# Axial attention, state-space block and MLP over a 64 by 64 grid

A Trainium2 kernel in raw Bass, and a series of changes to it. Each change is traced through the code, then its result is given.

The kernel runs rotary attention along both axes of a 64 by 64 grid with 64 channels, then a state-space block and a small MLP, each fed by a layer norm. Every engine has its own unrolled program in one block, and explicit semaphores are the only order between engines. The eight PSUM banks are split into `ring` (three), `score` (two), `p_turn` (two) and `oz` (one); ring uses are counted by `ring_at`, `ring_filled` and `drained`. In each of the 16 attention units the tensor engine forms scores, the vector engine subtracts the row maximum, the scalar engine takes the exponential, and the tensor engine transposes the result into `PT` and multiplies it with `v_bd` into `oz`. The 41 state-space steps then reuse the same banks and much of the same SBUF under other names.

## The inputs

The reference program's inputs, by name, type and shape:

~~~text
x: float32 [1, 64, 64, 64]
L0_conv_sin_i: float32 [1, 64, 16]
L0_conv_cos_i: float32 [1, 64, 16]
L0_conv_sin_j: float32 [1, 64, 16]
L0_conv_cos_j: float32 [1, 64, 16]
L0_conv_gia: float32 [64]
L0_conv_bia: float32 [64]
L0_conv_gib: float32 [64]
L0_conv_bib: float32 [64]
L0_conv_Wq_i: float32 [64, 64]
L0_conv_Wkv_i: float32 [64, 128]
L0_conv_Wo_i: float32 [64, 64]
L0_conv_bo_i: float32 [64]
L0_conv_gja: float32 [64]
L0_conv_bja: float32 [64]
L0_conv_gjb: float32 [64]
L0_conv_bjb: float32 [64]
L0_conv_Wq_j: float32 [64, 64]
L0_conv_Wkv_j: float32 [64, 128]
L0_conv_Wo_j: float32 [64, 64]
L0_conv_bo_j: float32 [64]
L1_conv_ln1_w: float32 [64]
L1_conv_ln1_b: float32 [64]
L1_conv_in_proj_w: float32 [328, 64]
L1_conv_conv_w: float32 [192, 4]
L1_conv_conv_b: float32 [192]
L1_conv_dt_bias: float32 [8]
L1_conv_A_log: float32 [8]
L1_conv_D_param: float32 [8]
L1_conv_ssm_norm_w: float32 [128]
L1_conv_out_proj_w: float32 [64, 128]
L1_conv_ff_g: float32 [64]
L1_conv_ff_v: float32 [64, 64]
L1_conv_ff_b: float32 [64]
L1_conv_ln2_w: float32 [64]
L1_conv_ln2_b: float32 [64]
L1_conv_fc1_g: float32 [64]
L1_conv_fc1_v: float32 [64, 64]
L1_conv_fc1_b: float32 [64]
L1_conv_fc2_g: float32 [64]
L1_conv_fc2_v: float32 [64, 64]
L1_conv_fc2_b: float32 [64]
~~~

## The kernel

This version passes the check below. Parts that the changes do not touch are left out, as marked.

~~~python
from contextlib import ExitStack
import numpy as np
import concourse.bass as bass
from concourse import mybir
F32 = mybir.dt.float32
ALU = mybir.AluOpType
ACT = mybir.ActivationFunctionType
AX = mybir.AxisListType.X
P = 128
GRID = 64
DIM = 64
HEADS, HD = 4, 16
SSM_H, SSM_P, STATE = 8, 16, 32
INNER = SSM_H * SSM_P
LN_EPS = 1e-5
TILES = GRID // 2
CT = 8
CHUNKS = TILES // CT
CW = CT * GRID
ATT_CHUNKS = 2 * CHUNKS
UNITS = 2 * ATT_CHUNKS
ATT_STEPS = 26
CONSTS = dict(ident=P, swap_sign=1, head_mask=2, v_mask=2 * HD, tri=GRID, tri_quarter=GRID,
              later=P, ident2=GRID, mean_bd=P, sp_mask=2)
PARAMS = dict(wqkv_j=3 * DIM, cos_j=GRID, sin_j=GRID, wqkv_i=3 * DIM, wo_j=P, wo_i=P,
# ... lines 26 to 28 left out
COLS = dict(ga_j=1, ba_j=1, gb_j=1, bb_j=1, ga_i=1, ba_i=1, gb_i=1, bb_i=1, bo_j=1, bo_i=1, ln1_w=1,
# ... lines 30 to 36 left out
FOLD_STEP = 4
XT_STEP = (16, 17, 18, 20)
UT_STEP = (18, 19, 20, 22)
XP_STEP = (19, 19, 20, 20, 21, 21, 22, 22)
# ... lines 41 to 62 left out
GROUPS = ((0, 8), (8, 16), (16, 24), (24, 28), (28, 32))
SQUARE_STEP = (20, 22, 27, 31, 33)
PROJ_STEP = (22, 24, 29, 32, 34)
NORM_STEP = (25, 27, 32, 35, 37)
MLP_STEPS = ((28, 29, 30), (28, 30, 31), (36, 37, 38), (37, 38, 39), (38, 39, 40))
TAIL_STEP = 33
SSM_STEPS = 41
LAPS = 3
SOFTPLUS_STEP = 8
DT_STEP = 23
DT_PARTS = ((0, 2 * len(XP_STEP)), (2 * len(XP_STEP), TILES))
# ... lines 74 to 108 left out
def build(nc, x, consts, params, cols, out):
# ... lines 110 to 123 left out
    turned = nc.dram_tensor("attention_j_turned", (GRID, GRID, DIM), F32, kind="Internal").ap()
    turned_w = turned.rearrange("i (m g a k) c -> a m g i k c", m=2, g=CHUNKS, a=2)
    turned_r = turned.rearrange("(u t i) j c -> t i j u c", t=2, i=2)
    with ExitStack() as ctx:
        def sb(name, shape, where=ctx):
            return where.enter_context(nc.sbuf_tensor(name, shape, F32))
        def sem(name):
            return ctx.enter_context(nc.semaphore(name))
        ring = ctx.enter_context(nc.psum_tensor("ring", [P, 3 * CW], F32))
        score = ctx.enter_context(nc.psum_tensor("score", [P, 2 * CW], F32))
        p_turn = ctx.enter_context(nc.psum_tensor("p_turn", [P, 2 * CW], F32))
        oz = ctx.enter_context(nc.psum_tensor("oz", [P, CW], F32))
        RING = [ring[:, CW * b:CW * b + CW] for b in range(3)]
        SCORE, PT = ([t[:, CW * b:CW * b + CW] for b in range(2)] for t in (score, p_turn))
        OUT, OUT_Z = oz[:, 0:CW // 2], oz[:, CW // 2:CW]
        DEC, YT = (SCORE[0], SCORE[1], oz[:, :]), PT
        GB = (RING[2][:, 0:4 * GRID], RING[2][:, 4 * GRID:8 * GRID])
        def bank_of(r):
            tail = (RING[ring_side[tail_at]], RING[ring_side[tail_at + 1]]) + DEC
            return RING[ring_side[r]] if r < tail_at else tail[(r - tail_at) % len(tail)]
# ... lines 144 to 146 left out
        def cst(name):
            return c_sb[:, co[name][0]:co[name][1]]
        def par(name):
            return p_sb[:, po[name][0]:po[name][1]]
        def col(name, a=0, b=P):
            return l_sb[a:b, lo[name][0]:lo[name][1]]
# ... lines 153 to 221 left out
        ssm.close()
        dt_tmp = y_t[:, 0, 0:3, :].rearrange("p a n -> p (a n)")[:, 0:5 * TILES * SSM_H].rearrange("p (k n) -> p k n", k=5)
        xth = [ap.rearrange("p (t n) -> p t n", t=4) for ap in (y_t[:, 1, 0, :], y_t[:, 0, 3, :])]
        y_sq = y_t[:, 0, 0:2, :]
        y_n, y_o = y_t[:, 0, 2, :], y_t[:, 0, 3, :]
        flat_back = [back[:, 4 * k:4 * k + 4, :].rearrange("p u n -> p (u n)") for k in range(4)]
        h_t, f_1 = flat_back[0:2], flat_back[2:4]
        rms_r, z_th, f_2, rms_l = y_t[:, 1, 0, :], y_t[:, 1, 1:3, :], y_t[:, 1, 1:3, :], y_t[:, 1, 3, :]
        ident_in = sem("ident_in")
        consts_in = sem("consts_in")
        params_in = sem("params_in")
        cols_in = sem("cols_in")
        turned_out = sem("turned_out")
        out_done = sem("out_done")
        eps_set = sem("eps_set")
        v_zeroed = sem("v_zeroed")
        sin_signed = sem("sin_signed")
        late_in = sem("late_in")
        mid_in = sem("mid_in")
        w_scaled = sem("w_scaled")
        bias_made = sem("bias_made")
        bias_here = sem("bias_here")
        taps_ready = sem("taps_ready")
        out_scaled = sem("out_scaled")
        out_folded = sem("out_folded")
        w_out_ready = sem("w_out_ready")
        nrm_sq = sem("nrm_sq")
        nrm_sum = sem("nrm_sum")
        nrm_log = sem("nrm_log")
        nrm_rs = sem("nrm_rs")
        nrm_ready = sem("nrm_ready")
        a_exped = sem("a_exped")
# ... lines 254 to 266 left out
        rotated = sem("rotated")
        k_swapped = sem("k_swapped")
        q_swapped = sem("q_swapped")
        q_ready = sem("q_ready")
# ... lines 271 to 335 left out
        def filled(eng, use):
            r = ring_at[use]
            eng.wait_ge(ring_filled, r + 1)
            return bank_of(r)
        def drained(eng, use):
            kind, g = use
            signal, count = {
                "xr": (xn_ready, g + 1), "v": (v_copied, g + 1), "k": (rotated, 4 * g + 2), "q": (rotated, 4 * g + 4),
                "vt": (v_ready, 2 * g + 2), "wo": (wo_biased, g + 1), "yt": (y_turned, g + 1),
                "xt": (x1_ready, g + 1), "ut": (u2_ready, g + 1), "bc": (bc_biased, g + 1),
                "z0": (z_ready, 2 * g + 1), "z1": (z_ready, 2 * g + 2), "xp": (dtv_ready, g + 1),
                "ms": (rms_logged, g + 1), "op": (y_normed, g + 1), "yo": (z1_ready, g + 1),
                "ht": (h_ready, g + 1), "f1": (f1_ready, g + 1), "f2": (f2_ready, g + 1),
                "fo": (o_added, g + 1), "fold": (w_out_ready, 1)}[kind]
            eng.wait_ge(signal, count)
# ... lines 351 to 354 left out
        def x_rows_of(a):
            return back[:, 4 * a:4 * a + 4, :].rearrange("p u n -> p (u n)")
        def x_tiles(first, end):
            return x_tok[:, first // 2:end // 2, :].rearrange("p u n -> p (u n)")
        def in_chunk(o):
            return slice(GRID * (GROUPS[o][0] % CT), GRID * (GROUPS[o][0] % CT + GROUPS[o][1] - GROUPS[o][0]))
        def side(o):
            return min(o, 1) if o != 2 else 0
        def tiled(ap):
            return ap.rearrange("p (t j) -> p t j", j=GRID)
        def x_of(layer, q):
            return x_tok[:, 4 * q:4 * q + 4, :].rearrange("p u n -> p (u n)")
        def groups(ap):
            return ap.rearrange("p (a c) -> p a c", c=DIM)
# ... lines 369 to 373 left out
        def pair_of(use):
            return score if use == ("q", 0) else ring
        def middle(use):
            return pair_of(use)[:, CW // 2:3 * CW // 2]
        def half_of(use, r):
            return pair_of(use)[:, CW // 2 * (r + 1):CW // 2 * (r + 2)]
        def in_order(d, ap):
            if d == 0:
                return ap
            return ap.rearrange("p (s r j) -> p r s j", r=2, j=GRID // 2)
        def as_made(d, ap):
            if d == 0:
                return ap
            return ap.rearrange("p (r s j) -> p r s j", r=2, j=GRID // 2)
        def table_of(d, ap):
            return wide(ap) if d == 0 else ap.rearrange("p (t j) -> p t j", j=GRID)
        def wide(ap, n=CT):
            return ap.unsqueeze(1).broadcast_to([ap.shape[0], n, ap.shape[1]])
        def deep(ap, n):
            return ap.unsqueeze(2).broadcast_to([ap.shape[0], ap.shape[1], n])
        HALVES = [(tau, ip) for tau in range(2) for ip in range(2)]
        def part_of(tile, q, tau, ip):
            return tile[64 * tau:64 * tau + 64, 4 * q:4 * q + 4, DIM * ip:DIM * ip + DIM]
# ... lines 397 to 402 left out
        def _(sp):
            first, late = po["wqkv_i"][0], po["cos_i"][0]
            for a in range(CHUNKS):
                sp.dma_start(x_rows_of(a)[0:64, :], x_rows[0, :, CW * a:CW * a + CW]).then_inc(xa_in[a], 16)
                if a == 0:
                    sp.dma_start(p_sb[:, :first], params[:, :first]).then_inc(params_in, 16)
                    sp.dma_start(l_sb[:, :], cols).then_inc(cols_in, 16)
            sp.dma_start(p_sb[:, first:late], params[:, first:late]).then_inc(mid_in, 16)
            sp.dma_start(p_sb[:, late:], params[:, late:]).then_inc(late_in, 16)
            def swap(g, slot):
                sp.wait_ge(rotated, 4 * g + 2 * slot + 2)
                if g >= 1:
                    sp.wait_ge((k_added, q_ready)[slot], g)
                for odd in range(2):
                    sp.dma_start(rot_swap[odd:P:2, slot, :], rot_sin[1 - odd:P:2, slot, :]).then_inc((k_swapped, q_swapped)[slot], 16)
            for g in range(CHUNKS):
                swap(g, 0)
                swap(g, 1)
            for q in range(CHUNKS):
                for tau, ip in HALVES:
                    sp.dma_start(part_of(x_tok, q, tau, ip), x_v[tau, ip, :, 4 * q:4 * q + 4]).then_inc(x_in, 16)
            for g in range(CHUNKS):
                swap(CHUNKS + g, 0)
                sp.wait_ge(y_turned, g + 1)
                for a in range(2):
                    for m in range(2):
                        sp.dma_start(turned_w[a, m, g],
                                     y_tok[64 * a:64 * a + 64, g, :].rearrange("p (k m c) -> p k m c", k=4, m=2)[:, :, m, :])\
                            .then_inc(turned_out, 16)
                swap(CHUNKS + g, 1)
            sp.wait_ge(turned_out, 64 * CHUNKS)
            for q in range(CHUNKS):
                for tau, ip in HALVES:
                    sp.dma_start(part_of(back, q, tau, ip), turned_r[tau, ip, :, 4 * q:4 * q + 4]).then_inc(back_in[q], 16)
            sp.wait_ge(u_starts, 3)
            for q in range(CHUNKS):
                sp.wait_ge(u2_ready, q + 1)
                for dst, half, shift in ((ut_a, 1, 1), (ut_b, 0, 2), (ut_b, 1, 3)):
                    for m in range(2):
                        src = u2[64 * m:64 * m + 64, q, :].rearrange("p (t j) -> p t j", j=GRID)
                        sp.dma_start(dst[64 * half:64 * half + 64, CT * q:CT * q + CT, m, shift:GRID],
                                     src[:, :, 0:GRID - shift]).then_inc(ut_in[q], 16)
            for o in range(len(GROUPS)):
                sp.wait_ge(o_added, o + 1)
                store(sp, o, 0)
                if o < CHUNKS - 2:
                    store(sp, o, 1)
            sp.wait_ge(out_done, 64 * len(GROUPS))
        @block.tensor
        def _(pe):
            def mm(dst, lhsT, rhs, start=True, stop=True):
                return pe.matmul(dst, lhsT, rhs, start=start, stop=stop, skip_group_check=True)
            def turn(dst, src, n=4):
                for k in range(n):
                    last = pe.transpose(dst[:, P * k:P * k + P], src[:, P * k:P * k + P], cst("ident"))
                return last
            pe.wait_ge(cols_in, 16)
            pe.wait_ge(params_in, 16)
            def biases(d):
                for k, which in enumerate(("ba", "bb", "bb")):
                    for m in range(2):
                        rows = slice(64 * m, 64 * m + 64)
                        last = mm(oz[rows, 3 * d + k:3 * d + k + 1], par("wqkv_" + "ji"[d])[rows, DIM * k:DIM * k + DIM],
                                  col(which + "_" + "ji"[d])[rows, :])
                last.then_inc(bias_made, 1)
            biases(0)
            pe.wait_ge(ident_in, 16)
            def take(use):
                r = ring_at[use]
                tail = 2 + len(DEC)
                if r >= tail_at + tail:
                    drained(pe, order[r - tail])
                elif r >= tail_at + 2:
                    pe.wait_ge(dec_exped, TILES)
                else:
                    for held in ring_before[r]:
                        drained(pe, held)
                return bank_of(r)
            def att_use(use):
                kind, g = use
                if kind in ("xt", "ut", "xp"):
                    ssm_use(use)
                    return
                dst = take(use)
                d, c = divmod(g, CHUNKS)
                if kind in ("q", "k", "v"):
                    at = DIM * ("q", "k", "v").index(kind)
                    pe.wait_ge(w_scaled, 2 * d + 2)
                    if d == 0:
                        pe.wait_ge(xn_ready, c + 1)
                    else:
                        pe.wait_ge(xi_ready, CHUNKS)
                    for r in range(2):
                        for a in range(2):
                            last = mm(half_of(use, r)[64 * a:64 * a + 64, :], w_att[d][64 * r:64 * r + 64, at:at + DIM],
                                      xn_cols(d, c, r, a))
                elif kind == "xr":
                    pe.wait_ge(ln_done, g + 1)
                    last = turn(dst, xhat[:, g % 2, :])
                elif kind == "vt":
                    pe.wait_ge(v_copied, g + 1)
                    last = turn(dst, v_sb[:, :])
                elif kind == "wo":
                    pe.wait_ge(o_ready, 2 * g + 2)
                    pe.wait_ge(mid_in, 16)
                    last = mm(dst[:, :], par("wo_j" if d == 0 else "wo_i"), o_t[:, g % 2, :])
                elif kind == "yt":
                    pe.wait_ge(y_ready, g + 1)
                    for u in range(2):
                        for k in range(2):
                            last = pe.transpose(dst[:, P * (2 * k + u):P * (2 * k + u) + P],
                                                y_t[:, 0, g, P * (2 * u + k):P * (2 * u + k) + P], cst("ident"))
                elif kind == "fold":
                    pe.wait_ge(out_scaled, 1)
                    for hh in range(2):
                        last = mm(dst[:, DIM * hh:DIM * hh + DIM], w_ops[:, P * hh:P * hh + P], par("ff_vt"))
                last.then_inc(ring_filled, 1)
            def ssm_use(use):
# ... lines 521 to 550 left out
                elif kind == "ms":
# ... lines 552 to 556 left out
                    for hh in range(1 if c < CHUNKS - 1 else 2):
                        last = mm(dst[:, 0:w.stop - w.start], cst("mean_bd"), y_sq[:, hh, w], start=hh == 0,
                                  stop=c < CHUNKS - 1 or hh == 1)
                elif kind == "op":
                    w = in_chunk(c)
                    pe.wait_ge(gated, GROUPS[c][1] // 4)
                    for hh in range(2):
                        last = mm(dst[:, 0:w.stop - w.start], w_ofd[:, hh, :, :].rearrange("p s c -> p (s c)"),
                                  y_g[:, GROUPS[c][0] // CT, hh, :, :].rearrange("p t j -> p (t j)")[:, w], start=hh == 0, stop=hh == 1)
                elif kind == "yo":
# ... lines 567 to 571 left out
                elif kind == "f1":
                    w = in_chunk(c)
                    pe.wait_ge(h_ready, c + 1)
                    last = mm(dst[:, 0:w.stop - w.start], par("fc1_vt"), h_t[side(c)][:, w])
                elif kind == "f2":
                    w = in_chunk(c)
                    pe.wait_ge(f1_ready, c + 1)
                    last = mm(dst[:, 0:w.stop - w.start], par("fc2_vt"), f_1[side(c)][:, w])
                elif kind == "fo":
                    pe.wait_ge(f2_ready, c + 1)
                    last = turn(dst, f_2[:, side(c), in_chunk(c)], (GROUPS[c][1] - GROUPS[c][0]) // 2)
                last.then_inc(ring_filled, 1)
            for use in att_steps[-1]:
                att_use(use)
                if use == ("vt", 0):
                    pe.wait_ge(mid_in, 16)
                    biases(1)
            pe.wait_ge(consts_in, 16)
            for n in range(ATT_STEPS):
                if n < UNITS:
                    g, u = divmod(n, 2)
                    if u == 0:
                        pe.wait_ge(q_ready, g + 1)
                        pe.wait_ge(k_ready, 2 * g + 2)
                    if n >= 1:
                        pe.wait_ge(s_centred, n)
                    for k in range(2):
                        for m in range(2):
                            at = CW // 2 * u + P * k + GRID * m
                            for a in range(2):
                                for hp in range(2):
                                    rows = slice(64 * a + 32 * hp, 64 * a + 32 * hp + 32)
                                    dst = SCORE[hp][64 * a:64 * a + 64, 256 * k:256 * k + 256]
                                    last = mm(dst.rearrange("p (r m j) -> p m r j", r=2, m=2)[:, m], q_rot[rows, g % 2, at:at + GRID],
                                              k_bd[rows, g % 2, :, at:at + GRID])
                    last.then_inc(scored, 1)
                for use in att_slots[n][0]:
                    att_use(use)
                if 1 <= n <= UNITS:
                    e = n - 1
                    pe.wait_ge(exped, e + 1)
                    for hp in range(2):
                        if e >= 1:
                            pe.wait_ge(p_copied, 2 * e + hp - 1)
                        turn(PT[hp], prob[:, e % 2, 4 * hp:4 * hp + 4, :].rearrange("p k n -> p (k n)")).then_inc(p_turned, 1)
                for use in att_slots[n][1]:
                    att_use(use)
                if 1 <= n <= UNITS:
                    e = n - 1
                    g, u = divmod(e, 2)
                    pe.wait_ge(p_copied, 2 * e + 2)
                    if u == 0:
                        pe.wait_ge(v_ready, 2 * g + 2)
                    if e >= 1:
                        pe.wait_ge(o_ready, e)
                    else:
                        pe.wait_ge(bias_here, 2)
                    pts = prob_t[:, e % 2, :, :].rearrange("p (hp k r) n -> p hp r k n", hp=2, k=2)
                    for k in range(2):
                        for a in range(2):
                            for h in range(HEADS):
                                mm(OUT[32 * h:32 * h + 32, P * k + GRID * a:P * k + GRID * a + GRID],
                                   v_bd[:, g % 2, 16 * u + 8 * k + 4 * a + h, :], pts[:, h // 2, h % 2, k, GRID * a:GRID * a + GRID])
                    for h in range(HEADS):
                        last = mm(OUT_Z[32 * h:32 * h + 32, :], cst("v_mask"), pts[:, h // 2, h % 2, :, :])
                    last.then_inc(av_done, 1)
                for use in att_slots[n][2]:
                    att_use(use)
            for use in ssm_before:
                ssm_use(use)
            for m in range(SSM_STEPS):
                if m < TILES:
                    pe.wait_ge(a_masked, m + 1)
                    if m >= LAPS:
                        pe.wait_ge(dec_exped, m - LAPS + 1)
                    mm(DEC[m % LAPS][:, :], cst("later"), a_msk[:, m % LAPS, :, :].rearrange("p h t -> p (h t)"))\
                        .then_inc(decayed, 1)
                e = m - 2
                if 0 <= e < TILES:
# ... lines 651 to 693 left out
        def ln_shape(m):
            n = ln_tiles(m)[1] - ln_tiles(m)[0]
            return n, GRID * n
        def ln_vector_a(v, m):
            ln_mean(v, m)
            ln_centre(v, m)
        def ln_source(m):
            return x_tiles(*ln_tiles(m)) if m >= CHUNKS else x_rows_of(m)
        def ln_mean(v, m):
            src = ln_source(m)
            n, w = ln_shape(m)
            v.tensor_reduce(ln_s[:, m, 0:n], groups(src), AX, ALU.add).then_inc(ln_sum, 1)
            v.wait_ge(ln_sum, m + 1)
            v.tensor_scalar(ln_n[:, m, 0:n], ln_s[:, m, 0:n], -1.0 / DIM, None, ALU.mult).then_inc(ln_negmean, 1)
        def ln_centre(v, m):
            src = ln_source(m)
            n, w = ln_shape(m)
            v.wait_ge(ln_negmean, m + 1)
            v.tensor_tensor(groups(cen[:, m % 2, 0:w]), groups(src), deep(ln_n[:, m, 0:n], DIM), ALU.add).then_inc(ln_centred, 1)
        def ln_scalar_a(a, m):
            n, w = ln_shape(m)
# ... lines 715 to 717 left out
            a.activation(sqr[:, m % 2, 0:w], cen[:, m % 2, 0:w], ACT.Square).then_inc(ln_squared, 1)
        def ln_vector_b(v, m):
            n, w = ln_shape(m)
            v.wait_ge(ln_squared, m + 1)
            v.tensor_reduce(ln_v[:, m, 0:n], groups(sqr[:, m % 2, 0:w]), AX, ALU.add).then_inc(ln_var, 1)
        def ln_scalar_b(a, m):
            n, w = ln_shape(m)
            a.wait_ge(ln_var, m + 1)
            a.activation(ln_l[:, m, 0:n], ln_v[:, m, 0:n], ACT.Ln, bias=eps_col[:, 0:1], scale=1.0 / DIM).then_inc(ln_log, 1)
            a.wait_ge(ln_log, m + 1)
            a.activation(ln_r[:, m, 0:n], ln_l[:, m, 0:n], ACT.Exp, scale=-0.5).then_inc(ln_rstd, 1)
        def ln_vector_c(v, m):
            n, w = ln_shape(m)
            v.wait_ge(ln_rstd, m + 1)
            if m >= 2:
                wait_ln_turned(v, m - 2)
            v.tensor_tensor(groups(xhat[:, m % 2, 0:w]), groups(cen[:, m % 2, 0:w]), deep(ln_r[:, m, 0:n], DIM), ALU.mult)\
                .then_inc(ln_done, 1)
        def k_sum(engine, g):
            d = g // CHUNKS
            engine.wait_ge(k_swapped, 32 * g + 32)
            engine.wait_ge(rotated, 4 * g + 2)
            engine.tensor_tensor(in_order(d, k_rot[:, :]), as_made(d, rot_cos[:, 0, :]), as_made(d, rot_swap[:, 0, :]), ALU.add)\
                .then_inc(k_added, 1)
        def q_sum(engine, g):
            d = g // CHUNKS
            engine.wait_ge(q_swapped, 32 * g + 32)
            engine.wait_ge(rotated, 4 * g + 4)
            engine.tensor_tensor(in_order(d, q_rot[:, g % 2, :]), as_made(d, rot_cos[:, 1, :]), as_made(d, rot_swap[:, 1, :]), ALU.add)\
                .then_inc(q_ready, 1)
        def k_mask(engine, g, r):
            engine.tensor_scalar(k_bd[:, g % 2, r, :], k_rot[:, :], cst("head_mask")[:, r:r + 1], None, ALU.mult).then_inc(k_ready, 1)
        @block.vector
        def _(v):
            v.memset(eps_col[:, 0:1], LN_EPS)
            v.memset(eps_col[:, 1:2], 4 * LN_EPS)
            v.memset(eps_col[:, 2:3], 0.0).then_inc(eps_set, 1)
            v.wait_ge(xa_in[0], 32)
            ln_vector_a(v, 0)
            v.wait_ge(xa_in[1], 32)
            ln_mean(v, 1)
            ln_vector_b(v, 0)
            ln_centre(v, 1)
            ln_vector_c(v, 0)
            v.wait_ge(bias_made, 1)
            v.tensor_copy(b_att[:, 0:3], oz[:, 0:3]).then_inc(bias_here, 1)
            v.wait_ge(sin_signed, 1)
            v.wait_ge(bias_here, 1)
            v.wait_ge(consts_in, 16)
            v.wait_ge(params_in, 16)
            def late_weights():
                v.wait_ge(late_in, 16)
                v.wait_ge(cols_in, 16)
                v.tensor_tensor(w_ops[:, :], par("w_out"), par("norm_w"), ALU.mult).then_inc(out_scaled, 1)
                for k, n in enumerate(("ff", "fc1", "fc2")):
                    v.tensor_tensor(nrm_q[:, k, :], par(f"{n}_v"), par(f"{n}_v"), ALU.mult).then_inc(nrm_sq, 1)
                v.wait_ge(nrm_sq, 3)
                v.tensor_reduce(nrm_s[:, :], nrm_q[:, :, :], AX, ALU.add).then_inc(nrm_sum, 1)
                v.tensor_scalar(d_half[:, :], par("d_par"), 0.5, None, ALU.mult).then_inc(d_ready, 1)
                v.tensor_tensor(w_xdt[:, 0:INNER], par("w_xbc")[:, 0:INNER], par("tap_a")[:, 0:INNER], ALU.mult).then_inc(taps_ready, 1)
# ... lines 778 to 781 left out
            def late_scales():
# ... lines 783 to 787 left out
                v.wait_ge(d_ready, 1)
                v.tensor_tensor(d_ident[:, :, :], wide(cst("ident2"), SSM_H), deep(d_half[:, :], GRID), ALU.mult)\
                    .then_inc(d_ident_ready, 1)
            def dt_slices(part):
                cols_of = slice(SSM_H * DT_PARTS[part][0], SSM_H * DT_PARTS[part][1])
                return [dt_tmp[:, k, cols_of] for k in range(5)], [dt_fin[:, k, cols_of] for k in range(2)]
            def softplus_a(part):
                T, F = dt_slices(part)
                v.wait_ge(dtv_ready, DT_PARTS[part][1] // 2)
                v.scalar_tensor_tensor(T[1], T[0], -1.0, T[0], ALU.mult, ALU.max).then_inc(dt_chain, 1)
            def softplus_b(part):
                T, F = dt_slices(part)
                v.wait_ge(dt_act, 3 * part + 1)
                v.tensor_scalar(F[1], F[0], 1.0, None, ALU.add).then_inc(dt_chain, 1)
                v.wait_ge(dt_chain, 6 * part + 2)
                v.scalar_tensor_tensor(T[3], F[1], -1.0, F[0], ALU.add, ALU.subtract).then_inc(dt_chain, 1)
            def softplus_c(part):
                T, F = dt_slices(part)
# ... lines 806 to 808 left out
                v.wait_ge(dt_chain, 6 * part + 4)
                v.tensor_tensor(T[2], T[2], T[3], ALU.subtract).then_inc(dt_chain, 1)
                v.wait_ge(dt_chain, 6 * part + 5)
                v.scalar_tensor_tensor(T[1], T[0], 0.0, T[2], ALU.max, ALU.add).then_inc(dt_chain, 1)
                v.wait_ge(dt_chain, 6 * part + 6)
                v.wait_ge(a_ready, 1)
# ... lines 815 to 817 left out
            def xp_use(n):
                src = filled(v, ("xp", n))[:, 0:2 * (INNER + SSM_H)].rearrange("p (t w) -> p t w", t=2)
                v.wait_ge(y_turned, CHUNKS)
                v.tensor_tensor(xv[:, 2 * n:2 * n + 2, :], src[:, :, 0:INNER], wide(par("conv_bx"), 2), ALU.add).then_inc(xv_ready, 1)
                v.tensor_tensor(dt_tmp[:, 0, 2 * SSM_H * n:2 * SSM_H * (n + 1)].rearrange("p (t h) -> p t h", t=2),
                                src[:, :, INNER:INNER + SSM_H], wide(par("dt_bias"), 2), ALU.add).then_inc(dtv_ready, 1)
            def att_use(use):
                kind, g = use
                if kind in ("k", "q"):
                    slot = ("k", "q").index(kind)
                    filled(v, use)
                    d = g // CHUNKS
                    if g >= 1:
                        v.wait_ge((k_added, q_ready)[slot], g)
                        v.wait_ge((k_swapped, q_swapped)[slot], 32 * g)
                    if d == 1:
                        v.wait_ge(sin_signed, 2)
                        v.wait_ge(late_in, 16)
                    bias = b_att[:, 3 * d + 1 - slot:3 * d + 2 - slot]
                    for dst, table in ((rot_cos, par("cos_" + "ji"[d])), (rot_sin, sin_s[d][:, :])):
                        v.scalar_tensor_tensor(dst[:, slot, :].rearrange("p (t j) -> p t j", j=GRID),
                                               middle(use).rearrange("p (t j) -> p t j", j=GRID), bias, table_of(d, table),
                                               ALU.add, ALU.mult).then_inc(rotated, 1)
                elif kind == "xt":
                    src = filled(v, use)
                    v.wait_ge(x_halved, g + 1)
                    v.scalar_tensor_tensor(x_of(0, g), src[:, :], 0.5, flat_back[g], ALU.mult, ALU.add).then_inc(x1_ready, 1)
                    v.wait_ge(x1_ready, g + 1)
                    ln_vector_a(v, CHUNKS + g)
                elif kind == "xp":
                    xp_use(g)
                elif kind == "fold":
                    src = filled(v, use)
                    for hh in range(2):
                        for s in range(2):
                            last = v.tensor_scalar(w_ofd[:, hh, s, :], src[:, DIM * hh:DIM * hh + DIM],
                                                   cst("sp_mask")[:, s:s + 1], None, ALU.mult)
                    last.then_inc(w_out_ready, 1)
            for use in att_steps[-1]:
                att_use(use)
                if use == ("q", 0):
                    ln_vector_b(v, 1)
                    ln_vector_c(v, 1)
                    v.wait_ge(xa_in[2], 32)
                    ln_vector_a(v, 2)
                    k_sum(v, 0)
                    v.wait_ge(k_added, 1)
                    k_mask(v, 0, 1)
                    q_sum(v, 0)
                    v.wait_ge(bias_made, 2)
                    v.tensor_copy(b_att[:, 3:6], oz[:, 3:6]).then_inc(bias_here, 1)
            for n in range(ATT_STEPS):
                if n == FOLD_STEP - 1:
                    late_weights()
                if n == FOLD_STEP + 1:
                    late_scales()
                if n < UNITS:
                    v.wait_ge(scored, n + 1)
                    sc = score[:, :].rearrange("p (h j) -> p h j", j=GRID)
                    v.tensor_reduce(s_max[:, n % 2, :], sc, AX, ALU.max).then_inc(s_maxed, 1)
                e = n - 2
                if 0 <= e < UNITS:
                    g, u = divmod(e, 2)
                    v.wait_ge(z_inverted, e + 1)
                    if u == 0 and g >= 2:
                        filled(v, ("wo", g - 2))
                    v.tensor_tensor(o_t[:, g % 2, CW // 2 * u:CW // 2 * (u + 1)], OUT, z_inv[:, e % 2, :], ALU.mult).then_inc(o_ready, 1)
                if n < UNITS:
                    v.wait_ge(s_maxed, n + 1)
                    if n >= 2:
                        v.wait_ge(exped, n - 1)
                    v.tensor_tensor(s_cen[:, n % 2, :, :], sc, deep(s_max[:, n % 2, :], GRID), ALU.subtract)\
                        .then_inc(s_centred, 1)
                if n == 1:
                    ln_vector_b(v, 3)
                for use in att_steps[n]:
                    if use[0] in ("k", "q"):
                        att_use(use)
                    if use == ("q", 1):
                        ln_vector_c(v, 3)
                if n == 0:
                    ln_vector_b(v, 2)
                    ln_vector_c(v, 2)
                    v.wait_ge(xa_in[3], 32)
                    ln_vector_a(v, 3)
                g, odd = divmod(n, 2)
                if odd and 0 <= g - 2 < ATT_CHUNKS:
                    c = g - 2
                    v.wait_ge(wo_biased, c + 1)
                    v.scalar_tensor_tensor(y_t[:, c // CHUNKS, c % CHUNKS, :], wo_e[:, :], 1.0, wo_b[:, :], ALU.min, ALU.add)\
                        .then_inc(y_ready, 1)
                for use in att_steps[n]:
                    if use[0] not in ("k", "q"):
                        att_use(use)
                for q in range(CHUNKS):
                    if n == XT_STEP[q] + 1:
                        ln_vector_b(v, CHUNKS + q)
                    if n == UT_STEP[q] - 1:
                        ln_vector_c(v, CHUNKS + q)
# ... lines 917 to 928 left out
            def z_use(use):
# ... lines 930 to 934 left out
                v.scalar_tensor_tensor(z_s[:, c % 2, hh, :, :].rearrange("p t j -> p (t j)"), z_th[:, hh, :], 1.0, src[:, :],
                                       ALU.add, ALU.mult).then_inc(z_ready, 1)
            def bc_silu(c):
                v.wait_ge(bc_tanh, c + 1)
# ... lines 939 to 953 left out
            for m in range(SSM_STEPS):
# ... lines 955 to 972 left out
                for use in ssm_steps[m]:
# ... lines 974 to 978 left out
                    elif kind == "op":
# ... lines 980 to 983 left out
                        v.wait_ge(y_normed, c + 1)
                        v.tensor_scalar(y_o[:, w], y_n[:, w], nrm_g[:, 0:1], col("ff_b"), ALU.mult, ALU.add).then_inc(yo_ready, 1)
                    elif kind == "yo":
                        x = x_tiles(*GROUPS[c])
                        v.tensor_tensor(x, x, filled(v, use)[:, 0:x.shape[1]], ALU.add).then_inc(z1_ready, 1)
                        v.wait_ge(z1_ready, c + 1)
                        ln_vector_a(v, 2 * CHUNKS + c)
                    elif kind == "f2":
                        w = in_chunk(c)
                        v.tensor_scalar(f_2[:, side(c), w], filled(v, use)[:, 0:w.stop - w.start], nrm_g[:, 2:3], col("fc2_b"),
                                        ALU.mult, ALU.add).then_inc(f2_ready, 1)
                    elif kind == "fo":
                        x = x_tiles(*GROUPS[c])
                        v.tensor_tensor(x, x, filled(v, use)[:, 0:x.shape[1]], ALU.add).then_inc(o_added, 1)
                if m == SOFTPLUS_STEP:
                    softplus_a(1)
# ... lines 1000 to 1019 left out
        def _(a):
            for q in range(CHUNKS):
                a.dma_start(x_rows_of(q)[64:128, :], x_rows[1, :, CW * q:CW * q + CW]).then_inc(xa_in[q], 16)
                if q == 0:
                    a.dma_start(c_sb[:, :P], consts[:, :P]).then_inc(ident_in, 16)
# ... lines 1025 to 1029 left out
            def late_weights():
# ... lines 1031 to 1035 left out
                a.activation(nrm_r[:, :], nrm_l[:, :], ACT.Exp, scale=-0.5).then_inc(nrm_rs, 1)
            def att_use(use):
                kind, g = use
                if kind == "v":
                    filled(a, use)
                    d = g // CHUNKS
                    if g >= 1:
                        filled(a, ("vt", g - 1))
                    a.wait_ge(bias_here, 1 + d)
                    a.activation(in_order(d, v_sb[:, :]), as_made(d, middle(use)), ACT.Identity,
                                 bias=b_att[:, 3 * d + 2:3 * d + 3]).then_inc(v_copied, 1)
                elif kind == "vt":
                    src = filled(a, use)
                    if g >= 2:
                        a.wait_ge(av_done, 2 * (g - 2) + 2)
                    else:
                        a.wait_ge(v_zeroed, 1)
                    for m in range(2):
                        rows = slice(64 * m, 64 * m + 64)
                        a.activation(v_bd[rows, g % 2, :, HD * m:HD * m + HD], src[rows, :].rearrange("p (t d) -> p t d", d=HD),
                                     ACT.Identity).then_inc(v_ready, 1)
                elif kind == "xr":
                    src = filled(a, use)
                    a.activation(xn_j[:, 4 * g:4 * g + 4, :, :].rearrange("p k h i -> p (k h i)"), src[:, :], ACT.Identity)\
                        .then_inc(xn_ready, 1)
                elif kind == "wo":
                    src = filled(a, use)
                    if g >= 1:
                        a.wait_ge(y_ready, g)
                    bias = col("bo_" + "ji"[g // CHUNKS])
                    e, b = wo_e[:, :], wo_b[:, :]
                    a.wait_ge(cols_in, 16)
                    if g >= CHUNKS:
                        src = src.rearrange("p (k r j) -> p k r j", k=CT, r=2)
                        e, b = (ap.rearrange("p (k j r) -> p k r j", k=CT, r=2) for ap in (e, b))
                    a.activation(e, src, ACT.Exp, bias=bias).then_inc(wo_exped, 1)
                    a.wait_ge(wo_exped, g + 1)
                    a.activation(b, src, ACT.Relu, bias=bias).then_inc(wo_biased, 1)
                elif kind == "ut":
                    src = filled(a, use)
                    a.wait_ge(turned_out, 64 * CHUNKS)
                    a.activation(u2[:, g, :], src[:, :], ACT.Identity, bias=col("ln1_b"), scale=col("ln1_w")).then_inc(u2_ready, 1)
                    a.wait_ge(u2_ready, g + 1)
                    for m in range(2):
                        a.activation(ut_a[0:64, CT * g:CT * g + CT, m, :],
                                     u2[64 * m:64 * m + 64, g, :].rearrange("p (t j) -> p t j", j=GRID), ACT.Identity)\
                            .then_inc(ut_here, 1)
                elif kind == "yt":
                    src = filled(a, use)
                    a.activation(y_tok[:, g, :], src[:, :], ACT.Identity).then_inc(y_turned, 1)
# ... lines 1086 to 1096 left out
            for use in att_steps[-1]:
# ... lines 1098 to 1100 left out
                if use == ("vt", 0):
                    ln_scalar_a(a, 2)
                    a.wait_ge(consts_in, 16)
                    a.wait_ge(k_added, 1)
                    a.activation(k_bd[:, 0, 0, :], k_rot[:, :], ACT.Identity, scale=cst("head_mask")[:, 0:1]).then_inc(k_ready, 1)
                att_use(use)
            for n in range(ATT_STEPS):
# ... lines 1108 to 1119 left out
                if n < UNITS:
                    a.wait_ge(s_centred, n + 1)
                    if n >= 2:
                        a.wait_ge(p_turned, 2 * n - 2)
                    a.activation(prob[:, n % 2, :, :].rearrange("p k n -> p (k n)"),
                                 s_cen[:, n % 2, :, :].rearrange("p h j -> p (h j)"), ACT.Exp).then_inc(exped, 1)
                if 0 <= e < UNITS:
                    a.wait_ge(av_done, e + 1)
# ... lines 1128 to 1243 left out
        def _(gp):
# ... lines 1245 to 1282 left out
            for q in range(CHUNKS):
                quarter = back[:, 4 * q:4 * q + 4, :].rearrange("p u n -> p (u n)")
                gp.wait_ge(back_in[q], 64)
                gp.tensor_scalar(quarter, quarter, 0.5, -1.0, ALU.mult, ALU.add).then_inc(halved, 1)
                gp.wait_ge(halved, q + 1)
                gp.wait_ge(x_in, 64 * CHUNKS)
                gp.tensor_tensor(quarter, quarter, x_of(0, q), ALU.add).then_inc(x_halved, 1)
            gp.wait_ge(y_ready, ATT_CHUNKS)
            gp.memset(dtx[:, :, :, :, :, :], 0.0).then_inc(ssm_zeroed, 1)
# ... lines 1292 to 1304 left out
            for m in range(SSM_STEPS):
# ... lines 1306 to 1319 left out
                if m - 2 in SQUARE_STEP[0:CHUNKS - 1]:
                    c = SQUARE_STEP.index(m - 2)
                    gp.wait_ge(before, count)
                    gp.wait_ge(y_squared, c + 1)
                    gp.tensor_tensor(y_sq[:, 0, :], y_sq[:, 0, :], y_sq[:, 1, :], ALU.add).then_inc(squares_added, 1)
                    before, count = squares_added, c + 1
def constants():
# ... lines 1327 to 1330 left out
    def put(name, value):
        c[:, co[name][0]:co[name][1]] = value
# ... lines 1333 to 1346 left out
def stack(*rows):
    a = np.concatenate(rows, axis=0)
    return np.concatenate([a, np.zeros((P - a.shape[0], a.shape[1]), a.dtype)], axis=0)
def two(w):
    z = np.zeros_like(w)
    return np.concatenate([np.concatenate([w, z], 1), np.concatenate([z, w], 1)], 0)
def pack(inp):
# ... lines 1354 to 1359 left out
    def put(name, value):
        p[:, po[name][0]:po[name][1]] = value
    def put_col(name, value):
        c[:value.shape[0], lo[name][0]] = value
    pair = np.arange(HD) ^ 1
    for d in "ji":
# ... lines 1366 to 1371 left out
        at = np.arange(GRID) if d == "j" else np.concatenate([np.tile(np.arange(r, GRID, 2), CT) for r in range(2)])
        put(f"cos_{d}", np.tile(l0(f"cos_{d}")[0].T[:, at], (2 * HEADS, 1)))
        put(f"sin_{d}", np.tile(l0(f"sin_{d}")[0].T[pair][:, at], (2 * HEADS, 1)))
        for k in ("ga", "ba", "gb", "bb"):
            put_col(f"{k}_{d}", np.tile(l0(k[0] + d + k[1]), 2))
        put_col(f"bo_{d}", np.tile(l0(f"bo_{d}"), 2))
# ... lines 1378 to 1394 left out
    for n in ("ff", "fc1", "fc2"):
        put(f"{n}_v", np.concatenate([l1(f"{n}_v")] * 2, 0))
        put_col(f"{n}_g", np.tile(l1(f"{n}_g"), 2))
        put_col(f"{n}_b", np.tile(l1(f"{n}_b"), 2))
# ... lines 1399 to 1402 left out
    for n in ("ln1_w", "ln1_b", "ln2_w", "ln2_b"):
        put_col(n, np.tile(l1(n), 2))
# ... lines 1405 to 1407 left out
def kernel(**inputs):
# ... lines 1409 to 1414 left out
    aps = {n: nc.dram_tensor(n, a.shape, mybir.dt.from_np(a.dtype), kind="ExternalInput").ap() for n, a in arrays.items()}
    out = nc.dram_tensor("out", (1, GRID, GRID, DIM), F32, kind="ExternalOutput").ap()
# ... lines 1417 to 1420 left out
~~~

## The check

Each version is built for the chip and then run in the instruction-level simulator with its race detector on. The run must end, and the outputs must be finite and agree with the reference within bounds. A version can fail by a data race (a PSUM bank conflict among them), a semaphore race, a deadlock, NaN or inf, wrong values, a read of memory that it has not written, or a refusal by the build. The simulator fills memory that was never written with NaN and refuses most reads of bytes that still belong to an earlier tile.

## Change 1, to the kernel above

~~~diff
--- before.py
+++ after.py
@@ -238,6 +238,7 @@
         sin_signed = sem("sin_signed")
         late_in = sem("late_in")
         mid_in = sem("mid_in")
+        blank_set = sem("blank_set")
         w_scaled = sem("w_scaled")
         bias_made = sem("bias_made")
         bias_here = sem("bias_here")
@@ -452,10 +453,15 @@
         def _(pe):
             def mm(dst, lhsT, rhs, start=True, stop=True):
                 return pe.matmul(dst, lhsT, rhs, start=start, stop=stop, skip_group_check=True)
+            def blank(n, cols):
+                for _ in range(n):
+                    mm(PT[0][:, 0:cols], y_t[:, 1, 3, 0:P], y_t[:, 1, 3, 0:cols])
             def turn(dst, src, n=4):
                 for k in range(n):
                     last = pe.transpose(dst[:, P * k:P * k + P], src[:, P * k:P * k + P], cst("ident"))
                 return last
+            pe.wait_ge(blank_set, 1)
+            blank(4, CW)
             pe.wait_ge(cols_in, 16)
             pe.wait_ge(params_in, 16)
             def biases(d):
@@ -466,6 +472,7 @@
                                   col(which + "_" + "ji"[d])[rows, :])
                 last.then_inc(bias_made, 1)
             biases(0)
+            blank(2, CW)
             pe.wait_ge(ident_in, 16)
             def take(use):
                 r = ring_at[use]
@@ -582,10 +589,15 @@
                     last = turn(dst, f_2[:, side(c), in_chunk(c)], (GROUPS[c][1] - GROUPS[c][0]) // 2)
                 last.then_inc(ring_filled, 1)
             for use in att_steps[-1]:
+                if use == ("k", 0):
+                    blank(1, CW // 2)
+                if use == ("xr", 1):
+                    blank(2, CW // 2)
                 att_use(use)
                 if use == ("vt", 0):
                     pe.wait_ge(mid_in, 16)
                     biases(1)
+                    blank(4, CW // 2)
             pe.wait_ge(consts_in, 16)
             for n in range(ATT_STEPS):
                 if n < UNITS:
@@ -752,6 +764,7 @@
             v.memset(eps_col[:, 0:1], LN_EPS)
             v.memset(eps_col[:, 1:2], 4 * LN_EPS)
             v.memset(eps_col[:, 2:3], 0.0).then_inc(eps_set, 1)
+            v.memset(y_t[:, 1, 3, :], 0.0).then_inc(blank_set, 1)
             v.wait_ge(xa_in[0], 32)
             ln_vector_a(v, 0)
             v.wait_ge(xa_in[1], 32)
~~~

The change zeroes `y_t[:, 1, 3, :]` on the vector engine, signals `blank_set`, and has the tensor engine run extra matmuls on it into `PT[0]` at several early points. Two things are to be checked: whether every later write into `y_t[:, 1, 3, :]` comes after the last `blank` has read it, and whether `PT[0]` holds nothing that another instruction still needs when a `blank` writes it.

`CHUNKS` is 32 // 8 = 4 and `ATT_CHUNKS` is 8, so the vector store into `y_t[:, c // CHUNKS, c % CHUNKS, :]` reaches `y_t[:, 1, 3, :]` only at c = 7, in step n = 19. It stands behind `v.wait_ge(wo_biased, c + 1)`, a count of 8. The scalar engine adds the eighth after `filled` for `("wo", 7)`, and the tensor engine signals that entry on a matmul that waits for `o_ready` 16. Every `blank` stands earlier on the tensor queue, and the Trainium skill's page "TensorE: Matmul & The Clock Gate" says matmuls complete in program order. The reads are finished before that store. They also follow the memset, through `pe.wait_ge(blank_set, 1)`, and no wait precedes the memset.

`PT[0]` is 512 fp32 columns, one bank of `p_turn`. Its first attention writer is `turn(PT[hp], ...)` at n = 1, behind all the `blank` calls on the same queue, and only those transposes raise `p_turned`. `blank` signals nothing, so its zeros are overwritten unused.

Verdict: it passes the check.

Result: the version passed the check.

## Change 2, on top of change 1

~~~diff
--- before.py
+++ after.py
@@ -460,8 +460,6 @@
                 for k in range(n):
                     last = pe.transpose(dst[:, P * k:P * k + P], src[:, P * k:P * k + P], cst("ident"))
                 return last
-            pe.wait_ge(blank_set, 1)
-            blank(4, CW)
             pe.wait_ge(cols_in, 16)
             pe.wait_ge(params_in, 16)
             def biases(d):
~~~

The change removes the tensor engine's only wait on `blank_set` together with the opening `blank(4, CW)`, while the vector memset and the later `blank` calls stay. Two things are to be checked: whether some other wait puts the memset of `y_t[:, 1, 3, :]` before the `blank(2, CW)` after `biases(0)`, and whether the `blank` calls in the `att_steps[-1]` loop are likewise ordered after it.

With the opening lines gone, the tensor engine's program starts with `pe.wait_ge(cols_in, 16)` and `pe.wait_ge(params_in, 16)`. Both semaphores are raised by the sync engine's copies into `l_sb` and `p_sb`. `biases(0)` adds no wait, and `blank(2, CW)` comes next, reading `y_t[:, 1, 3, 0:P]` and `y_t[:, 1, 3, 0:cols]` with cols = 512. The writer is the vector engine's fourth memset, whose only signal is `blank_set`. No wait on the tensor engine names that semaphore any more, and neither copy depends on the vector engine. The two engines run independently, so this read has no order against the memset: a race on `y_t`.

The calls in the `att_steps[-1]` loop stand later, past `ident_in`. Uses such as `xr` wait for `ln_done` there, but no such wait reaches back to the matmuls already issued.

On the chip the products go only to `PT[0]`, which the transposes of step n = 1 overwrite before `p_turned`, so the outputs would not be harmed; the ordering rule is what breaks.

Verdict: it fails with a data race.

Result: the version failed with a data race.

~~~text
RaceCondition: Single-core race (core 0)
READ(y_t) without proper synchronization with prior op WRITE(y_t) which is DVE instruction #4, but this READ is only synchronized with DVE instructions through #0.
Prior Instruction I-2502 : DVE Memset out=[dt.float32@y_t_set+3584:[[4096, 128], [1, 512]]] mode=Const constant=0  update:S[blank_set]++1
Current Instruction I-234 :  PE Matmult out=[dt.float32@p_turn_set:[[1024, 128], [1, 512]]] in=[dt.float32@y_t_set+3584:[[4096, 128], [1, 512]], dt.float32@y_t_set+3584:[[4096, 128], [1, 128]]] start_tensor_calc=True stop_tensor_calc=True tile_size=(128, 128) tile_position=(0, 0) 
~~~

## Change 3, to the kernel above

~~~diff
--- before.py
+++ after.py
@@ -583,7 +583,7 @@
                 last.then_inc(ring_filled, 1)
             for use in att_steps[-1]:
                 att_use(use)
-                if use == ("vt", 0):
+                if use == ("v", 0):
                     pe.wait_ge(mid_in, 16)
                     biases(1)
             pe.wait_ge(consts_in, 16)
@@ -610,6 +610,8 @@
                 if 1 <= n <= UNITS:
                     e = n - 1
                     pe.wait_ge(exped, e + 1)
+                    if e == 0:
+                        drained(pe, ("k", 1))
                     for hp in range(2):
                         if e >= 1:
                             pe.wait_ge(p_copied, 2 * e + hp - 1)
@@ -735,15 +737,19 @@
                 .then_inc(ln_done, 1)
         def k_sum(engine, g):
             d = g // CHUNKS
-            engine.wait_ge(k_swapped, 32 * g + 32)
+            if g >= 1:
+                engine.wait_ge(k_swapped, 32 * g)
             engine.wait_ge(rotated, 4 * g + 2)
-            engine.tensor_tensor(in_order(d, k_rot[:, :]), as_made(d, rot_cos[:, 0, :]), as_made(d, rot_swap[:, 0, :]), ALU.add)\
+            engine.tensor_tensor(in_order(d, k_rot[:, :]), as_made(d, rot_cos[:, 0, :]), as_made(d, rot_swap[:, 0, :]),
+                                 ALU.add if g else ALU.subtract)\
                 .then_inc(k_added, 1)
         def q_sum(engine, g):
             d = g // CHUNKS
-            engine.wait_ge(q_swapped, 32 * g + 32)
+            if g >= 1:
+                engine.wait_ge(q_swapped, 32 * g)
             engine.wait_ge(rotated, 4 * g + 4)
-            engine.tensor_tensor(in_order(d, q_rot[:, g % 2, :]), as_made(d, rot_cos[:, 1, :]), as_made(d, rot_swap[:, 1, :]), ALU.add)\
+            engine.tensor_tensor(in_order(d, q_rot[:, g % 2, :]), as_made(d, rot_cos[:, 1, :]), as_made(d, rot_swap[:, 1, :]),
+                                 ALU.add if g else ALU.subtract)\
                 .then_inc(q_ready, 1)
         def k_mask(engine, g, r):
             engine.tensor_scalar(k_bd[:, g % 2, r, :], k_rot[:, :], cst("head_mask")[:, r:r + 1], None, ALU.mult).then_inc(k_ready, 1)
@@ -754,13 +760,13 @@
             v.memset(eps_col[:, 2:3], 0.0).then_inc(eps_set, 1)
             v.wait_ge(xa_in[0], 32)
             ln_vector_a(v, 0)
-            v.wait_ge(xa_in[1], 32)
-            ln_mean(v, 1)
             ln_vector_b(v, 0)
-            ln_centre(v, 1)
             ln_vector_c(v, 0)
             v.wait_ge(bias_made, 1)
-            v.tensor_copy(b_att[:, 0:3], oz[:, 0:3]).then_inc(bias_here, 1)
+            v.tensor_copy(b_att[:, 0:4], oz[:, 0:4]).then_inc(bias_here, 1)
+            v.wait_ge(xa_in[1], 32)
+            ln_vector_a(v, 1)
+            ln_vector_b(v, 1)
             v.wait_ge(sin_signed, 1)
             v.wait_ge(bias_here, 1)
             v.wait_ge(consts_in, 16)
~~~

The change moves `biases(1)` after `("v", 0)`, adds a `drained` wait, loosens swap waits, subtracts for chunk 0, widens the first `b_att` copy and reorders early layer-norm work. Two things are to be checked: whether `k_sum` and `q_sum` read `rot_swap` only after the swap for their own `g` has landed, and whether `oz[:, 3:4]` is written, with no concurrent writer, when `b_att[:, 0:4]` is copied.

`swap` starts two copies of 16 per slot, so `k_swapped` stands at 32 * g + 32 once the swap for g has landed. The new `k_sum` waits for 32 * g, and for g = 0 only for `rotated` 2, the very count that lets the swap begin; `q_sum` is loosened alike. `k_sum(v, 0)` is thus not ordered after the copy into `rot_swap`. That is a fault, but it stands later on the vector queue, after `("q", 0)`.

`biases(d)` writes columns 3 * d + k for k = 0 to 2, so `biases(0)` fills 0, 1 and 2, and column 3 belongs to `biases(1)`. The copy reads `oz[:, 0:4]` behind `bias_made` 1, which `biases(0)` alone raises. `biases(1)` follows `("v", 0)`, which waits for `xn_ready` 1; the scalar engine gives that after the `("xr", 0)` transposes, which wait for `ln_done` 1 from `ln_vector_c(v, 0)`. The copy is next after `ln_vector_c(v, 0)`, and `biases(0)` precedes those transposes on the tensor queue. No wait holds the copy for `biases(1)`, which lies behind all of these steps, so the copy reads column 3 of `oz` before anything has written it.

Verdict: it reads memory that it has not written, or goes out of bounds.

Result: the version read memory that it had not written, or went out of bounds.

~~~text
RuntimeError: Attempt to read data for psum tensor oz (id: 4) accessed memory that's partially uninitialized
~~~
